# A change to a kernel

A Trainium2 kernel in Tile. Each change is traced through the code before it is run; then its result is given, and at the end why.

## The inputs

From the reference program:

~~~python
kernel_name = 'mk_conv_attn_hybrid_d4_conv_nchw128_5daa79'
~~~

The reference program's inputs, by name, type and shape:

~~~text
x: float32 [4, 128, 48, 48]
L0_conv_ln1_g: float32 [128]
L0_conv_ln1_b: float32 [128]
L0_conv_in_proj_w: float32 [512, 128]
L0_conv_conv_w: float32 [256, 1, 3, 3]
L0_conv_conv_b: float32 [256]
L0_conv_x_proj_w: float32 [4, 40, 256]
L0_conv_dt_w: float32 [4, 256, 8]
L0_conv_dt_b: float32 [4, 256]
L0_conv_A_logs: float32 [4, 256, 16]
L0_conv_Ds: float32 [4, 256]
L0_conv_outn_g: float32 [256]
L0_conv_outn_b: float32 [256]
L0_conv_out_proj_w: float32 [128, 256]
L1_conv_w_off: float32 [27, 128, 3, 3]
L1_conv_b_off: float32 [27]
L1_conv_weight: float32 [128, 128, 3, 3]
L1_conv_gamma: float32 [128]
L1_conv_beta: float32 [128]
L1_conv_run_mean: float32 [128]
L1_conv_run_var: float32 [128]
L2_attn_tok_W: float32 [128, 128]
L2_attn_tok_b: float32 [128]
L2_attn_ln1_g: float32 [8, 128]
L2_attn_ln1_b: float32 [8, 128]
L2_attn_Wq: float32 [8, 128, 128]
L2_attn_bq: float32 [8, 128]
L2_attn_Wk: float32 [8, 128, 128]
L2_attn_bk: float32 [8, 128]
L2_attn_Wv: float32 [8, 128, 128]
L2_attn_bv: float32 [8, 128]
L2_attn_Wo: float32 [8, 128, 128]
L2_attn_bo: float32 [8, 128]
L2_attn_ln2_g: float32 [8, 128]
L2_attn_ln2_b: float32 [8, 128]
L2_attn_W1: float32 [8, 128, 512]
L2_attn_b1: float32 [8, 512]
L2_attn_W2: float32 [8, 512, 128]
L2_attn_b2: float32 [8, 128]
L2_attn_proj: float32 [8, 44, 16]
L2_attn_enc_lin_W: float32 [128, 10]
L2_attn_enc_lin_b: float32 [10]
L2_attn_dec_lin_W: float32 [10, 128]
L2_attn_dec_lin_b: float32 [128]
L2_ffn_gate_w: float32 [64, 128]
L2_ffn_gate_b: float32 [64]
L2_ffn_weight1: float32 [64, 129, 512]
L2_ffn_weight2: float32 [64, 513, 128]
L3_attn_qkv_w: float32 [384, 128]
L3_attn_qkv_b: float32 [384]
L3_attn_out_w: float32 [128, 128]
L3_attn_out_b: float32 [128]
L3_ffn_gate_w: float32 [64, 128]
L3_ffn_gate_b: float32 [64]
L3_ffn_weight1: float32 [64, 129, 512]
L3_ffn_weight2: float32 [64, 513, 128]
~~~

## The kernel

This version passes the check below. Parts that the changes do not touch are left out, as marked.

~~~python
from contextlib import ExitStack
import numpy as np
import concourse.bass as bass
import concourse.tile as tile
from concourse import mybir
from concourse.masks import make_identity
F32 = mybir.dt.float32
I32 = mybir.dt.int32
AF = mybir.ActivationFunctionType
ALU = mybir.AluOpType
AX = mybir.AxisListType
PSUM = bass.MemoryType.PSUM
DRAM = bass.MemoryType.DRAM
P = 128
NB = 4
C = 128
HW = 48
L = HW * HW
NT = L // P
BLK = 384
NBLK = L // BLK
G3 = BLK // P
DI = 256
ND = DI // P
NS = 16
NR = 8
NK = 4
CH = 768
NCH = L // CH
TAPS = 9
# ... lines 31 to 33 left out
NL = 8
NH2 = 8
DH2 = 16
NF = 44
DFF = 512
LAT = 10
FCH = -(-NH2 * NF // P)
VW = DH2 + 1
EPSF = 1e-4
NE = 64
HID = 512
NHC = HID // P
TOPK = 8
EG = 8
# ... lines 48 to 51 left out
class Env:
    def __init__(self, ctx, tc):
        self.tc, self.nc = tc, tc.nc
        nc = self.nc
        self.const = ctx.enter_context(tc.tile_pool(name="const", bufs=1))
        self.ident = self.const.tile([P, P], F32, name="ident")
        make_identity(nc, self.ident)
        self.ones_row = self.const.tile([1, P], F32, name="ones_row")
        nc.vector.memset(self.ones_row, 1.0)
        self.half = self.const.tile([P, NB * NT], F32, name="half")
        nc.vector.memset(self.half, -0.5)
# ... lines 63 to 65 left out
def _layer0(ctx, env, dr, io, table, off_tok):
    nc, tc, ident = env.nc, env.tc, env.ident
    cp = ctx.enter_context(tc.tile_pool(name="l0c", bufs=1))
    wp = ctx.enter_context(tc.tile_pool(name="l0w", bufs=1))
    sp = ctx.enter_context(tc.tile_pool(name="l0s", bufs=2))
    ps = ctx.enter_context(tc.tile_pool(name="l0p", bufs=4, space=PSUM))
    py = ctx.enter_context(tc.tile_pool(name="l0y", bufs=1, space=PSUM))
# ... lines 73 to 94 left out
    nc.vector.reduce_sum(dsum, Ds, axis=AX.X)
# ... lines 96 to 111 left out
    def norm(parts, mean, blk):
# ... lines 113 to 119 left out
        sq = sp.tile([P, n, BLK], F32, name="sq", tag="sq", bufs=1)
# ... lines 121 to 125 left out
        nc.scalar.activation(rs, vp, AF.Sqrt, bias=eps)
# ... lines 127 to 130 left out
    for b in range(NB):
        xb = wp.tile([P, 1, L], F32, name="xb")
        nc.sync.dma_start(xb[:, 0, :], io["x"][b])
        xn = wp.tile([P, L], F32, name="xn")
        xpad = wp.tile([P, ND, HW + 2, HW + 2], F32, name="xpad", tag="ypad")
        nc.gpsimd.memset(xpad, 0.0)
        for j in range(NBLK):
            cols = bass.ts(j, BLK)
            dev = norm(xb[:, :, cols], mean1, j)
            nc.scalar.activation(xn[:, cols], dev[:, 0, :], AF.Identity, bias=ln_b, scale=ln_g)
            for d in range(ND):
                pp = ps.tile([P, BLK], F32, name="pp", tag="ps")
# ... lines 143 to 151 left out
        for d in range(ND):
            for j in range(NBLK):
                pp = ps.tile([P, BLK], F32, name="pc", tag="ps")
# ... lines 155 to 172 left out
        for k in range(NK):
            u = u_wh if k % 2 else u_hw
            carry = None
            for ci in range(NCH):
                c = ci if k < 2 else NCH - 1 - ci
                at = c * CH
                xd = sp.tile([NR + 2 * NS, CH], F32, name="xd")
                delta = sp.tile([P, ND, CH], F32, name="delta")
                for s in range(CH // BLK):
                    sub = bass.ts(s, BLK)
                    pp = ps.tile([P, BLK], F32, name="pd", tag="ps")
# ... lines 184 to 192 left out
                rows = dr.tile([2 * NS, CH], F32, name="rows", bufs=2)
                nc.sync.dma_start(rows, xd[NR:, :])
                for s in range(CH // BLK):
                    sub = bass.ts(s, BLK)
                    for d in range(ND):
                        pp = ps.tile([P, BLK], F32, name="pt", tag="ps")
# ... lines 199 to 201 left out
                        bias = dtb[:, d, k : k + 1]
# ... lines 203 to 260 left out
                for d in range(ND):
# ... lines 262 to 268 left out
                    else:
                        dst = y[:, d, at : at + CH].rearrange("p (s f) -> p s f", f=BLK)
                        src = yp[:, d, :, :BLK]
                    nc.vector.tensor_add(dst, dst, src)
        xpad1 = wp.tile([P, HW + 2, HW + 2], F32, name="xpad1")
        nc.gpsimd.memset(xpad1, 0.0)
        tok = dr.tile([L, C], F32, name="tok", bufs=2)
        for j in range(NBLK):
            cols = bass.ts(j, BLK)
            yn = norm(y[:, :, cols], mean2, j)
            po = ps.tile([P, BLK], F32, name="po", tag="ps")
            for d in range(ND):
                nc.scalar.activation(
                    yn[:, d, :],
                    yn[:, d, :],
                    AF.Identity,
                    bias=ob[:, d : d + 1],
                    scale=og[:, d : d + 1],
                )
                pz = ps.tile([P, BLK], F32, name="pz", tag="ps")
                nc.tensor.matmul(
                    pz, ipT[:, DI + d * P : DI + (d + 1) * P], xn[:, cols], start=True, stop=True
                )
                z = sp.tile([P, BLK], F32, name="z", tag="e")
                nc.scalar.activation(z, pz, AF.Silu)
                nc.vector.tensor_mul(yn[:, d, :], yn[:, d, :], z)
            for d in range(ND):
                nc.tensor.matmul(po, opT[:, d, :], yn[:, d, :], start=d == 0, stop=d == ND - 1)
            nc.vector.tensor_add(xb[:, 0, cols], xb[:, 0, cols], po)
            nc.gpsimd.tensor_copy(
                xpad1[:, 1 + 8 * j : 9 + 8 * j, 1 : 1 + HW],
                xb[:, 0, cols].rearrange("p (r w) -> p r w", w=HW),
            )
            pt = ps.tile([P, G3, P], F32, name="ptr", tag="ps")
            for g in range(G3):
                nc.tensor.transpose(pt[:, g, :], xb[:, 0, (j * G3 + g) * P : (j * G3 + g + 1) * P], ident)
            xt = sp.tile([P, G3, P], F32, name="xt", tag="r")
            nc.scalar.copy(xt, pt)
            nc.scalar.dma_start(tok[cols, :].rearrange("(g p) c -> p g c", p=P), xt)
# ... lines 308 to 315 left out
        for j in range(NBLK):
            pf = ps.tile([P, BLK], F32, name="pf", tag="ps")
# ... lines 318 to 326 left out
            nc.scalar.activation(fo, pf[:NOFF, :], AF.Identity, bias=bo)
            pt = ps.tile([P, G3, NOFF], F32, name="pft", tag="ps")
            for g in range(G3):
                nc.tensor.transpose(pt[:, g, :], fo[:, bass.ts(g, P)], ident[:NOFF, :NOFF])
            i0 = b * NT + j * G3
            nc.vector.tensor_copy(off_tok[:, i0 : i0 + G3, :], pt)
def layer1(env, io, table, off, T):
    with ExitStack() as ctx:
        _layer1(ctx, env, io, table, off, T)
def _layer1(ctx, env, io, table, off, T):
    nc, tc, ident = env.nc, env.tc, env.ident
    cp = ctx.enter_context(tc.tile_pool(name="l1c", bufs=1))
    sp = ctx.enter_context(tc.tile_pool(name="l1s", bufs=2))
    ps = ctx.enter_context(tc.tile_pool(name="l1p", bufs=3, space=PSUM))
    po = ctx.enter_context(tc.tile_pool(name="l1o", bufs=2, space=PSUM))
    grid = cp.tile([P, 2, NT, TAPS], F32, name="grid")
    nc.sync.dma_start(grid, io["l1_grid"])
    w = cp.tile([P, TAPS, C], F32, name="w")
    nc.sync.dma_start(w, io["l1_w"])
    def row(name):
        t = cp.tile([P, C], F32, name=name)
        nc.scalar.dma_start(t, io[name].to_broadcast([P, C]))
        return t
    scale, shift, mean, var = (row("l1_" + n) for n in ("gamma", "beta", "mean", "var"))
    nc.vector.tensor_scalar_add(var, var, 1e-5)
    nc.scalar.sqrt(var, var)
    nc.vector.reciprocal(var, var)
    nc.vector.tensor_mul(scale, scale, var)
    nc.vector.tensor_mul(mean, mean, scale)
    nc.vector.tensor_sub(shift, shift, mean)
    for t in range(TAPS):
        nc.vector.tensor_mul(w[:, t, :], w[:, t, :], scale)
    for b in range(NB):
# ... lines 360 to 386 left out
        wq = sp.tile([P, NT, TAPS, 4], F32, name="wq")
        for q in range(4):
            nc.vector.tensor_mul(
                wq[:, :, :, q], (far if q // 2 else near)[:, 0], (far if q % 2 else near)[:, 1]
            )
        for i in range(NT):
            sT = sp.tile([P, TAPS, P], F32, name="sT")
            for t0 in range(0, TAPS, 3):
                pt = ps.tile([P, 3, P], F32, name="pt")
                for t in range(t0, t0 + 3):
                    g = sp.tile([P, 4 * C], F32, name="g", bufs=8)
                    j = i * TAPS + t
                    nc.gpsimd.indirect_dma_start(
                        out=g,
                        out_offset=None,
                        in_=table,
                        in_offset=bass.IndirectOffsetOnAxis(ap=idx[:, j : j + 1], axis=0),
                    )
                    gw = sp.tile([P, 4, C], F32, name="gw", bufs=4)
                    nc.vector.tensor_mul(
                        gw,
                        g.rearrange("p (q c) -> p q c", c=C),
                        wq[:, i, t, :].unsqueeze(2).to_broadcast([P, 4, C]),
                    )
                    for q in range(4):
                        nc.tensor.matmul(
                            pt[:, t - t0, :], gw[:, q, :], ident, start=q == 0, stop=q == 3
                        )
                nc.scalar.copy(sT[:, t0 : t0 + 3, :], pt)
            out = po.tile([P, C], F32, name="out")
            for t in range(TAPS):
                nc.tensor.matmul(out, sT[:, t, :], w[:, t, :], start=t == 0, stop=False)
            nc.tensor.matmul(out, env.ones_row, shift[:1, :], start=False, stop=True)
            nc.scalar.activation(T[:, b * NT + i, :], out, AF.Relu)
def moments(env, pool, src):
    nc = env.nc
    n = src.shape[1]
    st = pool.tile([P, n, nc.vector.BN_STATS_DIM], F32, name="bn_st", tag="bn_st")
    mv = pool.tile([P, n, nc.vector.BN_AGGR_DIM], F32, name="bn_mv", tag="bn_mv")
    for i in range(n):
        nc.vector.bn_stats(out=st[:, i, :], in_=src[:, i, :])
        nc.vector.bn_aggr(out=mv[:, i, :], in_=st[:, i, :])
    rstd = pool.tile([P, n], F32, name="rstd", tag="rstd")
    nc.vector.tensor_scalar_add(rstd, mv[:, :, 1], 1e-5)
    nc.gpsimd.tensor_tensor(rstd, rstd, env.half[:, :n], ALU.pow)
    return mv[:, :, 0], rstd
def normed_T(env, sp, ps, src, mean, rstd, i0, out, scale=1.0, bias=None):
    nc = env.nc
    xn = sp.tile([P, G3, C], F32, name="xn", tag="xn")
    for g in range(G3):
        i = i0 + g
        nc.vector.tensor_scalar(
            xn[:, g, :],
            src[:, i, :],
            mean[:, i : i + 1],
            rstd[:, i : i + 1],
            op0=ALU.subtract,
            op1=ALU.mult,
        )
    pt = ps.tile([P, BLK], F32, name="pt", tag="ps")
    for g in range(G3):
        nc.tensor.transpose(pt[:, bass.ts(g, P)], xn[:, g, :], env.ident)
    if bias is None:
        nc.scalar.copy(out, pt)
    else:
        nc.scalar.activation(out, pt, AF.Identity, bias=bias, scale=scale)
# ... lines 453 to 470 stand in the diff
        return ps.tile(list(shape), F32, name="psum", tag="ps")
    cols = load("l2_cols", [P, NL, NCOL])
    cos = load("l2_cos", [P, L])
    sin = load("l2_sin", [P, L])
    sq_sum = load("l2_sqsum", [P, NH2])
    own = load("l2_own", [P, FCH, NH2, VW])
    eps_row = load("l2_eps", [1, NH2 * VW])
    enc_w = load("l2_enc_w", [P, LAT])
    enc_b = load("l2_enc_b", [LAT, 1])
    dec_w = load("l2_dec_w", [LAT, C])
    dec_b = cp.tile([P, 1, C], F32, name="dec_b")
    nc.sync.dma_start(dec_b[:, 0, :], io["l2_dec_b"].to_broadcast([P, C]))
    tok_w = load("l2_tok_w", [P, C])
    tok_b = cp.tile([P, 1, C], F32, name="tok_b")
# ... lines 485 to 494 stand in the diff
        return slice(c * P, min((c + 1) * P, NF * NH2))
# ... lines 496 to 503 stand in the diff
        s6 = sp.tile([P, G3, nc.vector.BN_STATS_DIM], F32, name="s6", bufs=3)
        for g in range(G3):
            nc.vector.bn_stats(out=s6[:, g, :], in_=h[:, b * NT + j * G3 + g, :])
            nc.vector.bn_aggr(out=mv[:, j * G3 + g, :], in_=s6[:, g, :])
# ... lines 508 to 516 stand in the diff
                xn[:, g, :],
                h[:, b * NT + i, :],
                mv[:, i, 0:1],
                rstd[:, i : i + 1],
# ... lines 521 to 532 stand in the diff
    for b in range(NB):
        first = stats()
        for j in range(NBLK):
            nc.sync.dma_start(kept[:, at(b, j), :], h[:, at(b, j), :])
# ... lines 537 to 545 stand in the diff
                nc.tensor.matmul(pp[:, g, :], xT[:, bass.ts(g, P)], tok_w, start=True, stop=True)
            nc.vector.tensor_add(h[:, at(b, j), :], pp, pe[:, j * G3 : (j + 1) * G3, :])
# ... lines 548 to 568 stand in the diff
        pb = psum(P, 2, C)
# ... lines 570 to 576 stand in the diff
    def rotated(w, name, b0, b1, xT, j):
        a = bass.ts(j, BLK)
# ... lines 579 to 802 stand in the diff
def _experts(ctx, env, io, pre, T):
    nc, tc, ident = env.nc, env.tc, env.ident
    cp = ctx.enter_context(tc.tile_pool(name=pre + "c", bufs=1))
    wp = ctx.enter_context(tc.tile_pool(name=pre + "w", bufs=2))
    sp = ctx.enter_context(tc.tile_pool(name=pre + "s", bufs=2))
    ps = ctx.enter_context(tc.tile_pool(name=pre + "p", bufs=8, space=PSUM))
    w1_io, w2_io = io[pre + "w1"], io[pre + "w2"]
    npair = NB // 2
    def psum(*shape):
        return ps.tile(list(shape), F32, name="psum", tag="ps")
    gate_w = cp.tile([P, NE], F32, name="gate_w")
    nc.sync.dma_start(gate_w, io[pre + "gate_w"])
    gate_b = cp.tile([P, 1], F32, name="gate_b")
    for r in range(2):
        nc.sync.dma_start(gate_b[r * NE : (r + 1) * NE, :], io[pre + "gate_b"])
    b1 = cp.tile([NE, HID], F32, name="b1")
    nc.scalar.dma_start(b1, w1_io[:, C, :])
    b2 = cp.tile([NE, C], F32, name="b2")
    nc.scalar.dma_start(b2, w2_io[:, HID, :])
    pb = psum(P, NHC, NE)
    for f in range(NHC):
        nc.tensor.transpose(pb[:, f, :], b1[:, bass.ts(f, P)], ident[:NE, :NE])
    b1T = cp.tile([P, NE, NHC], F32, name="b1T")
    nc.vector.tensor_copy(b1T, pb.rearrange("p f e -> p e f"))
    pb = psum(P, NE)
    nc.tensor.transpose(pb, b2, ident[:NE, :NE])
    b2T = cp.tile([P, NE], F32, name="b2T")
    nc.vector.tensor_copy(b2T, pb)
    xh = cp.tile([P, NB * NT, C], F32, name="xh")
    G = cp.tile([P, npair, L], F32, name="G")
    for b in range(NB):
        Tb = T[:, b * NT : (b + 1) * NT, :]
        mean, rstd = moments(env, sp, Tb)
        half = slice(b % 2 * NE, (b % 2 + 1) * NE)
        for j in range(NBLK):
            pt = psum(P, BLK)
            for g in range(G3):
                i = j * G3 + g
                nc.vector.tensor_scalar(
                    xh[:, b * NT + i, :],
                    Tb[:, i, :],
                    mean[:, i : i + 1],
                    rstd[:, i : i + 1],
                    op0=ALU.subtract,
                    op1=ALU.mult,
                )
                nc.tensor.transpose(pt[:, bass.ts(g, P)], xh[:, b * NT + i, :], ident)
            xT = sp.tile([P, BLK], F32, name="xT")
            nc.scalar.copy(xT, pt)
            pg = psum(P, BLK)
            nc.tensor.matmul(pg[half, :], gate_w, xT, start=True, stop=True)
            nc.scalar.activation(
                G[half, b // 2, bass.ts(j, BLK)], pg[half, :], AF.Identity, bias=gate_b[half, :]
            )
    pooled = cp.tile([P, NE, NB], F32, name="pooled")
    for q in range(npair):
        p = G[:, q, :]
        mx = sp.tile([P, 1], F32, name="mx")
        nc.vector.reduce_max(mx, p, axis=AX.X)
        nc.vector.tensor_scalar_mul(mx, mx, -1.0)
        total = sp.tile([P, 1], F32, name="total")
        nc.scalar.activation(p, p, AF.Exp, bias=mx, accum_out=total)
        nc.vector.reciprocal(total, total)
        nc.vector.tensor_scalar_mul(p, p, total)
# ... lines 867 to 872 left out
        for j in range(NBLK):
            pt = psum(P, G3, P)
            for g in range(G3):
                nc.tensor.transpose(pt[:, g, :], p[:, bass.ts(j * G3 + g, P)], ident)
            nc.scalar.copy(GT[:, j * G3 : (j + 1) * G3, :], pt)
        for r in range(2):
            b = 2 * q + r
            pp = psum(P, NE)
            for i in range(NT):
                nc.tensor.matmul(
                    pp,
# ... lines 884 to 888 left out
            nc.vector.tensor_copy(pooled[:, :, b], pp)
    oT = cp.tile([P, NB, NE], F32, name="oT")
    for e0 in range(0, NE, EG):
        w1 = wp.tile([P, EG, HID], F32, name="w1")
        w2 = wp.tile([P, EG, NHC, C], F32, name="w2")
        nc.sync.dma_start(w1, w1_io[e0 : e0 + EG, :C, :].rearrange("e d f -> d e f"))
        for e in range(EG):
            nc.sync.dma_start(
                w2[:, e], w2_io[e0 + e, :HID, :].rearrange("(c f) o -> f c o", f=P)
            )
        ph = psum(P, EG, NHC, NB)
        for e in range(EG):
            for f in range(NHC):
                nc.tensor.matmul(
                    ph[:, e, f, :],
                    w1[:, e, bass.ts(f, P)],
# ... lines 905 to 908 left out
        hT = sp.tile([P, EG, NHC, NB], F32, name="hT")
        nc.vector.tensor_add(
            hT, ph, b1T[:, e0 : e0 + EG, :].unsqueeze(3).to_broadcast([P, EG, NHC, NB])
        )
        nc.scalar.activation(hT, hT, AF.Gelu)
        po = psum(P, EG, NB)
        for e in range(EG):
            for f in range(NHC):
                nc.tensor.matmul(
                    po[:, e, :], w2[:, e, f, :], hT[:, e, f, :], start=f == 0, stop=f == NHC - 1
                )
        nc.vector.tensor_add(
            oT[:, :, e0 : e0 + EG].rearrange("p b e -> p e b"),
            po,
            b2T[:, e0 : e0 + EG].unsqueeze(2).to_broadcast([P, EG, NB]),
        )
    for q in range(npair):
        pt = psum(P, C)
        nc.tensor.transpose(pt, oT[:, 2 * q : 2 * q + 2, :].rearrange("p b e -> p (b e)"), ident)
        o = sp.tile([P, C], F32, name="o")
        nc.scalar.copy(o, pt)
        for r in range(2):
            half = slice(r * NE, (r + 1) * NE)
            for j in range(NBLK):
                pp = psum(P, G3, C)
                for g in range(G3):
                    nc.tensor.matmul(
                        pp[:, g, :],
                        G[half, q, bass.ts(j * G3 + g, P)],
                        o[half, :],
# ... lines 939 to 942 left out
                nc.vector.tensor_add(T[:, i0 : i0 + G3, :], T[:, i0 : i0 + G3, :], pp)
def layer3(env, io, T):
    with ExitStack() as ctx:
        _layer3(ctx, env, io, T)
def _layer3(ctx, env, io, T):
    nc, tc, ident = env.nc, env.tc, env.ident
    cp = ctx.enter_context(tc.tile_pool(name="l3c", bufs=1))
    bp = ctx.enter_context(tc.tile_pool(name="l3b", bufs=2))
    sp = ctx.enter_context(tc.tile_pool(name="l3s", bufs=2))
    ps = ctx.enter_context(tc.tile_pool(name="l3p", bufs=1, space=PSUM))
    pa = ctx.enter_context(tc.tile_pool(name="l3a", bufs=1, space=PSUM))
    pb = ctx.enter_context(tc.tile_pool(name="l3x", bufs=2, space=PSUM))
    po = ctx.enter_context(tc.tile_pool(name="l3o", bufs=1, space=PSUM))
    def load(name, shape):
        t = cp.tile(shape, F32, name=name)
# ... lines 958 to 966 left out
    pr = ps.tile([1, C], F32, name="pr", tag="ps")
    nc.tensor.matmul(pr, v_b, oT_w, start=True, stop=True)
    nc.vector.tensor_add(o_b, o_b, pr)
    spread = [cp.tile([P, G3, P], F32, name=f"spread{i}") for i in range(2)]
    for s in spread:
        nc.gpsimd.memset(s, 0.0)
    def prepare(b):
        Tb = T[:, b * NT : (b + 1) * NT, :]
        mean, rstd = moments(env, sp, Tb)
        q = bp.tile([P, NP3, L], F32, name="q")
        k = bp.tile([P, NP3, L], F32, name="k")
        v = bp.tile([P, NT, NH3, 2 * DH3], F32, name="v")
        nc.gpsimd.memset(v, 1.0)
        for j in range(NBLK):
            at = bass.ts(j, BLK)
            xT = sp.tile([P, BLK], F32, name="xT")
            normed_T(env, sp, ps, Tb, mean, rstd, j * G3, xT)
            for s, dst in enumerate((q, k)):
                for p in range(NP3):
                    pq = ps.tile([P, BLK], F32, name="pq", tag="ps")
                    nc.tensor.matmul(pq, w_qk[:, s, p, :], xT, start=True, stop=True)
                    if s:
                        nc.scalar.activation(
                            dst[:, p, at], pq, AF.Identity, bias=b_qk[:, s, p : p + 1]
                        )
                    else:
                        nc.vector.tensor_scalar(
                            dst[:, p, at],
                            pq,
                            b_qk[:, s, p : p + 1],
                            DH3**-0.5,
                            op0=ALU.add,
                            op1=ALU.mult,
                        )
            pv = ps.tile([P, G3, C], F32, name="pv", tag="ps")
            for g in range(G3):
                nc.tensor.matmul(pv[:, g, :], xT[:, bass.ts(g, P)], w_v, start=True, stop=True)
            nc.scalar.copy(
                v[:, j * G3 : (j + 1) * G3, :, :DH3],
                pv.rearrange("p g (h d) -> p g h d", d=DH3),
            )
        return q, k, v
    def largest(q, k, j, p):
        neg = spread[p]
        for g in range(G3):
# ... lines 1012 to 1014 left out
            for s, at in enumerate(range(0, n, 512)):
                end = min(at + 512, n)
                sc = pa.tile([P, 2, 512], F32, name="sc")
                for r in range(2):
                    rows = slice(r * 64, r * 64 + 64)
# ... lines 1020 to 1026 left out
                if end == n:
                    own = sc[:, :, n - P - at : n - at]
# ... lines 1029 to 1036 left out
        at = bass.ts(j, BLK)
        nc.vector.tensor_add(q[:, p, at], q[:, p, at], pm)
    def attend(q, k, v, j, p, oT):
        out = po.tile([P, BLK], F32, name="out")
        last = (j + 1) * G3 - 1
        for t in range(last + 1):
            g0 = max(t - j * G3, 0)
            cols = slice(g0 * P, BLK)
            sc = pb.tile([P, 2, 512], F32, name="scT")
            for r in range(2):
                rows = slice(r * 64, r * 64 + 64)
# ... lines 1048 to 1056 left out
            if t >= j * G3:
                own = pT[:, :, g0 * P : (g0 + 1) * P]
# ... lines 1059 to 1077 left out
        rd = sp.tile([P, BLK], F32, name="rd")
# ... lines 1079 to 1084 left out
    def project(b, j, oT):
        pp = ps.tile([P, G3, C], F32, name="pp", tag="ps")
# ... lines 1087 to 1091 left out
    for b in range(NB):
# ... lines 1093 to 1095 left out
        for i, (j, p) in enumerate(steps):
            if i + 1 < len(steps):
                largest(q, k, *steps[i + 1])
            if p == 0:
                oT = sp.tile([P, BLK], F32, name="oT")
# ... lines 1101 to 1103 left out
def program(tc, io, out):
    with ExitStack() as ctx:
        env = Env(ctx, tc)
        nc = tc.nc
        with ExitStack() as conv:
            dr = conv.enter_context(tc.tile_pool(name="dr", bufs=1, space=DRAM))
# ... lines 1110 to 1113 left out
            state = ctx.enter_context(tc.tile_pool(name="state", bufs=1))
            T = state.tile([P, NB * NT, C], F32, name="T")
# ... lines 1116 to 1120 left out
        with tc.tile_pool(name="outs", bufs=3) as sp, tc.tile_pool(
# ... lines 1122 to 1125 left out
                    pt = ps.tile([P, BLK], F32, name="pt")
# ... lines 1127 to 1139 left out
def constants():
# ... lines 1141 to 1147 left out
    own = np.zeros((FCH * P, NH2, VW), np.float32)
# ... lines 1149 to 1164 left out
def layout(i):
# ... lines 1166 to 1175 left out
    cols = [l2["ln1_g"], l2["ln1_b"], l2["bq"], swapped(l2["bq"]), l2["bk"], swapped(l2["bk"])]
    cols += [l2["bv"], l2["ln2_g"], l2["ln2_b"]]
    cols += [l2["b1"][:, f : f + P] for f in range(0, DFF, P)]
    proj = np.zeros((NL, C, NH2 * NF), np.float32)
# ... lines 1180 to 1253 left out
~~~

## The check

Each version is built for the chip and then run in the instruction-level simulator with its race detector on. The run must end, and the outputs must be finite and agree with the reference within bounds. A version can fail by a data race, a semaphore race, a deadlock, NaN or inf, wrong values, a read of memory that it has not written, or a refusal by the build. The simulator fills memory that was never written with NaN and refuses most reads of bytes that still belong to an earlier tile. Tile gives a tile its slot at its first write; tiles of one tag take their slots in the order in which the code first writes them, while other ready work may be reordered; a deadlock over slots is found when the kernel is built.

## Change 1, to the kernel above

~~~diff
--- before.py
+++ after.py
@@ -453,18 +453,25 @@
 def layer2(env, io, T):
     with ExitStack() as ctx:
         _layer2(ctx, env, io, T)
+NBL = NB * NBLK
+LAG = 9
+PERIOD = 39
+ORDERED = set(
+    getattr(mybir.EngineType, e) for e in ("PE", "Activation", "DVE", "Pool")
+)
 LN1G, LN1B, BQ, BQS, BK, BKS, BV, LN2G, LN2B, B1 = range(10)
 NCOL = B1 + DFF // P
 def _layer2(ctx, env, io, T):
     nc, tc, ident, ones = env.nc, env.tc, env.ident, env.ones_row
     cp = ctx.enter_context(tc.tile_pool(name="l2c", bufs=1))
     wp = ctx.enter_context(tc.tile_pool(name="l2w", bufs=2))
-    bp = ctx.enter_context(tc.tile_pool(name="l2b", bufs=1))
+    bp = ctx.enter_context(tc.tile_pool(name="l2b", bufs=3))
     sp = ctx.enter_context(tc.tile_pool(name="l2s", bufs=2))
     dr = ctx.enter_context(tc.tile_pool(name="l2d", bufs=1, space=DRAM))
-    ps = ctx.enter_context(tc.tile_pool(name="l2p", bufs=8, space=PSUM))
+    ps = ctx.enter_context(tc.tile_pool(name="l2p", bufs=7, space=PSUM))
+    pcp = ctx.enter_context(tc.tile_pool(name="l2pc", bufs=1, space=PSUM))
     def load(name, shape):
-        t = cp.tile(shape, F32, name=name)
+        t = cp.tile(shape, F32, name=name, bufs=1)
         nc.sync.dma_start(t, io[name])
         return t
     def psum(*shape):
@@ -485,10 +492,9 @@
     nc.sync.dma_start(tok_b[:, 0, :], io["l2_tok_b"].to_broadcast([P, C]))
     full = cp.tile([P, P], F32, name="full")
     nc.vector.memset(full, EPSF)
-    e_bufs = [cp.tile([P, FCH * P], F32, name=f"e{n}") for n in range(4)]
+    e_bufs = [cp.tile([P, FCH * P], F32, name=f"e{n}") for n in range(G3)]
     for e in e_bufs:
         nc.gpsimd.memset(e[:, NF * NH2 :], 0.0)
-    e_next = [0]
     h = T
     kept = dr.tile([P, NB * NT, C], F32, name="kept")
     def chunk(c):
@@ -496,8 +502,8 @@
     def at(b, j):
         return slice(b * NT + j * G3, b * NT + (j + 1) * G3)
     def stats():
-        mv = sp.tile([P, NT, nc.vector.BN_AGGR_DIM], F32, name="mv", bufs=6)
-        rstd = sp.tile([P, NT], F32, name="rstd", bufs=6)
+        mv = sp.tile([P, NT, nc.vector.BN_AGGR_DIM], F32, name="mv", bufs=20)
+        rstd = sp.tile([P, NT], F32, name="rstd", bufs=20)
         return mv, rstd
     def measure(st, b, j):
         mv, rstd = st
@@ -508,9 +514,9 @@
         if j == NBLK - 1:
             nc.vector.tensor_scalar_add(rstd, mv[:, :, 1], 1e-5)
             nc.gpsimd.tensor_tensor(rstd, rstd, env.half[:, :NT], ALU.pow)
-    def normed(st, b, j, engine):
+    def normed(st, b, j, engine, name):
         mv, rstd = st
-        xn = sp.tile([P, G3, C], F32, name="xn", bufs=3)
+        xn = sp.tile([P, G3, C], F32, name=name, bufs=1)
         for g in range(G3):
             i = j * G3 + g
             engine.tensor_scalar(
@@ -521,12 +527,11 @@
                 op0=ALU.subtract,
                 op1=ALU.mult,
             )
-        pt = psum(P, BLK)
-        return xn, pt
+        return xn
     def transposed(xn, pt):
         for g in range(G3):
             nc.tensor.transpose(pt[:, bass.ts(g, P)], xn[:, g, :], ident)
-    pe = bp.tile([P, NT, C], F32, name="pe", tag="dk")
+    pe = bp.tile([P, NT, C], F32, name="dk")
     nc.scalar.dma_start(pe, io["l2_pe"])
     nc.gpsimd.tensor_add(pe, pe, tok_b.to_broadcast([P, NT, C]))
     st1 = []
@@ -537,9 +542,9 @@
             measure(first, b, j)
         st1.append(stats())
         for j in range(NBLK):
-            xn, pt = normed(first, b, j, nc.vector)
-            transposed(xn, pt)
-            xT = sp.tile([P, BLK], F32, name="uT", bufs=3)
+            pt = psum(P, BLK)
+            transposed(normed(first, b, j, nc.vector, "fn"), pt)
+            xT = sp.tile([P, BLK], F32, name="uT", bufs=1)
             nc.scalar.copy(xT, pt)
             pp = psum(P, G3, C)
             for g in range(G3):
@@ -548,21 +553,24 @@
             measure(st1[b], b, j)
     def weights(i):
         def weight(name, shape):
-            t = wp.tile(shape, F32, name=name)
+            t = wp.tile(shape, F32, name=name, bufs=1)
             nc.sync.dma_start(t, io["l2_" + name][i])
             return t
         w = {n: weight(n, [P, C]) for n in ("wq", "wk", "wqr", "wkr", "wv", "wo")}
         w["w1"] = weight("w1", [P, DFF])
         w["w2"] = weight("w2", [P, DFF // P, C])
         w["proj"] = weight("proj", [P, NH2 * NF])
+        w["rows"] = weight("rows", [1, 2, C])
+        w["col"] = lambda c: cols[:, i, c : c + 1]
+        return w
+    def prepare(w):
         nc.gpsimd.tensor_scalar_mul(w["proj"], w["proj"], DH2**-0.25)
-        w["col"] = lambda c: cols[:, i, c : c + 1]
         w["wv17"] = wp.tile([P, NH2, VW], F32, name="wv17")
         nc.gpsimd.memset(w["wv17"], 0.0)
         nc.gpsimd.tensor_copy(
             w["wv17"][:, :, :DH2], w["wv"].rearrange("p (h d) -> p h d", d=DH2)
         )
-        rows = weight("rows", [1, 2, C])
+        rows = w["rows"]
         pb = psum(1, C)
         nc.tensor.matmul(pb, w["col"](BV), w["wo"], start=True, stop=True)
         nc.vector.tensor_add(rows[:, 0, :], rows[:, 0, :], pb)
@@ -570,7 +578,6 @@
         nc.tensor.matmul(pb, ones, rows.rearrange("p r c -> p (r c)"), start=True, stop=True)
         w["bias"] = wp.tile([P, 2, C], F32, name="bias")
         nc.scalar.copy(w["bias"], pb)
-        return w
     def biased(w, r, b, j):
         hb = h[:, at(b, j), :]
         nc.gpsimd.tensor_add(hb, hb, w["bias"][:, r : r + 1, :].to_broadcast([P, G3, C]))
@@ -579,224 +586,309 @@
         pa, pb = psum(P, BLK), psum(P, BLK)
         nc.tensor.matmul(pa, w[name], xT, start=True, stop=True)
         nc.tensor.matmul(pb, w[name + "r"], xT, start=True, stop=True)
-        q = sp.tile([P, BLK], F32, name="q", bufs=3)
-        r = sp.tile([P, BLK], F32, name="r", bufs=3)
-        sq = sp.tile([P, BLK], F32, name="sq", bufs=3)
+        q = sp.tile([P, BLK], F32, name=name, bufs=1)
+        r = sp.tile([P, BLK], F32, name="r")
+        sq = sp.tile([P, BLK], F32, name=name + "sq", bufs=1)
         nc.vector.scalar_tensor_tensor(q, pa, b0, cos[:, a], op0=ALU.add, op1=ALU.mult)
+        nc.scalar.activation(sq, pa, AF.Square, bias=b0)
         nc.vector.scalar_tensor_tensor(r, pb, b1, sin[:, a], op0=ALU.add, op1=ALU.mult)
-        nc.scalar.activation(sq, pa, AF.Square, bias=b0)
         nc.gpsimd.tensor_add(q, q, r)
         return q, sq
-    def keys(w, s, b, j):
-        col = w["col"]
+    class Layer:
+        def __init__(self, i, first):
+            self.w = weights(i)
+            self.latent = i + 1 == NL // 2
+            self.next = None
+            self.first = first
+            self.second = [stats() for b in range(NB)]
+            self.image = [{} for b in range(NB)]
+            self.block = {}
+    def block(y, n):
+        b, j = divmod(n, NBLK)
+        return y.block.setdefault(n, {}), y.image[b], b, j
+    def k0(y, n):
+        t, s, b, j = block(y, n)
+        t["xn"] = normed(y.first[b], b, j, nc.gpsimd, "kn")
+        biased(y.w, 0, b, j)
+    def k1(y, n):
+        t, s, b, j = block(y, n)
+        col = y.w["col"]
+        if j % (NBLK // 2) == 0:
+            s.setdefault("dk", []).append(bp.tile([P, NT // 2, NH2 * NF], F32, name="dk"))
+            s.setdefault("v", []).append(bp.tile([P, NT // 2, NH2, VW], F32, name="v"))
         if j == 0:
-            s["xT"] = {}
-            s["dk"] = bp.tile([P, NT, NH2 * NF], F32, name="dk", tag="dk")
-            s["v"] = bp.tile([P, NT, NH2, VW], F32, name="v")
-            s["dg"] = bp.tile([P, NT, NH2], F32, name="dg")
+            s["dg"] = bp.tile([P, NT, NH2], F32, name="dg", bufs=2)
             s["kmax"] = sp.tile([P, NT, NH2], F32, name="kmax")
             s["xs"] = sp.tile([P, NBLK], F32, name="xs")
-        xn, pt = normed(s["st"], b, j, nc.gpsimd)
-        biased(w, 0, b, j)
-        transposed(xn, pt)
-        xT = sp.tile([P, BLK], F32, name="xT", bufs=2 * NBLK)
-        s["xT"][j] = xT
+        pt = psum(P, BLK)
+        transposed(t["xn"], pt)
+        t["xT"] = sp.tile([P, BLK], F32, name="xT", bufs=LAG + 2)
         nc.scalar.activation(
-            xT, pt, AF.Identity, bias=col(LN1B), scale=col(LN1G), accum_out=s["xs"][:, j : j + 1]
+            t["xT"],
+            pt,
+            AF.Identity,
+            bias=col(LN1B),
+            scale=col(LN1G),
+            accum_out=s["xs"][:, j : j + 1],
         )
-        k, sq = rotated(w, "wk", col(BK), col(BKS), xT, j)
+    def k2(y, n):
+        t, s, b, j = block(y, n)
+        col = y.w["col"]
+        t["k"], t["ksq"] = rotated(y.w, "wk", col(BK), col(BKS), t["xT"], j)
+    def k3(y, n):
+        t, s, b, j = block(y, n)
+        t0 = j * G3 % (NT // 2)
+        dk, v = s["dk"][2 * j // NBLK], s["v"][2 * j // NBLK]
         pv = psum(P, G3, C + NH2)
         for g in range(G3):
             a = bass.ts(g, P)
-            nc.tensor.matmul(pv[:, g, :C], xT[:, a], w["wv"], start=True, stop=True)
+            nc.tensor.matmul(pv[:, g, :C], t["xT"][:, a], y.w["wv"], start=True, stop=True)
         for g in range(G3):
             a = bass.ts(g, P)
-            nc.tensor.matmul(pv[:, g, C:], sq[:, a], sq_sum, start=True, stop=True)
-        for g in range(G3):
-            t = j * G3 + g
+            nc.tensor.matmul(pv[:, g, C:], t["ksq"][:, a], sq_sum, start=True, stop=True)
+        nc.scalar.copy(
+            v[:, t0 : t0 + G3, :, :DH2], pv[:, :, :C].rearrange("p g (h d) -> p g h d", d=DH2)
+        )
+        nc.scalar.copy(s["dg"][:, j * G3 : (j + 1) * G3, :], pv[:, :, C:])
+        for g in range(G3):
+            i = j * G3 + g
             pd = psum(P, NH2 * NF)
-            nc.tensor.matmul(pd, k[:, bass.ts(g, P)], w["proj"], start=True, stop=True)
+            nc.tensor.matmul(pd, t["k"][:, bass.ts(g, P)], y.w["proj"], start=True, stop=True)
+            nc.scalar.copy(dk[:, t0 + g, :], pd)
             nc.vector.reduce_max(
-                s["kmax"][:, t, :], pd.rearrange("p (h m) -> p h m", m=NF), axis=AX.X
+                s["kmax"][:, i, :], pd.rearrange("p (h m) -> p h m", m=NF), axis=AX.X
             )
-            nc.scalar.copy(s["dk"][:, t, :], pd)
-        tt = slice(j * G3, (j + 1) * G3)
-        nc.scalar.copy(
-            s["v"][:, tt, :, :DH2], pv[:, :, :C].rearrange("p g (h d) -> p g h d", d=DH2)
-        )
-        nc.scalar.copy(s["dg"][:, tt, :], pv[:, :, C:])
-    def context(w, s):
+    def largest_key(s):
         km = sp.tile([P, NH2], F32, name="km")
         nc.vector.reduce_max(km, s["kmax"].rearrange("p t h -> p h t"), axis=AX.X)
         kall = sp.tile([P, NH2], F32, name="kall")
         nc.gpsimd.partition_all_reduce(kall, km, P, bass.bass_isa.ReduceOp.max)
         nc.vector.tensor_scalar_mul(kall, kall, -1.0)
-        v = s["v"].rearrange("p t h d -> p (t h) d")
-        nc.scalar.activation(
-            v[:, :, DH2], s["dg"].rearrange("p t h -> p (t h)"), AF.Exp, scale=-1.0
-        )
-        nc.gpsimd.tensor_mul(
-            v[:, :, :DH2], v[:, :, :DH2], v[:, :, DH2:].to_broadcast([P, NT * NH2, DH2])
-        )
-        for hd in range(NH2):
-            d = s["dk"][:, :, hd * NF : (hd + 1) * NF]
-            nc.scalar.activation(d, d, AF.Exp, bias=kall[:, hd : hd + 1])
+        s["kall"] = kall
         xs = sp.tile([P, 1], F32, name="xs1")
         nc.vector.reduce_sum(xs, s["xs"], axis=AX.X)
-        xb = sp.tile([P, P], F32, name="xb")
-        nc.vector.tensor_scalar_mul(xb, full, xs)
-        pc = psum(P, FCH, NH2 * VW)
-        kv = sp.tile([P, FCH, NH2 * VW], F32, name="kv")
-        for c in range(FCH):
-            n = chunk(c).stop - chunk(c).start
-            out = pc[:n, c, :]
+        s["xb"] = sp.tile([P, P], F32, name="xb")
+        nc.vector.tensor_scalar_mul(s["xb"], full, xs)
+        s["pc"] = pcp.tile([P, FCH, NH2 * VW], F32, name="pc")
+        s["kv"] = sp.tile([P, FCH, NH2 * VW], F32, name="kv")
+    def norm_weights(s):
+        for half, v in enumerate(s["v"]):
+            dg = s["dg"][:, half * (NT // 2) : (half + 1) * (NT // 2), :]
+            nc.scalar.activation(v[:, :, :, DH2], dg, AF.Exp, scale=-1.0)
+    def weigh_values(s):
+        for v in s["v"]:
+            v = v.rearrange("p t h d -> p (t h) d")
+            nc.gpsimd.tensor_mul(
+                v[:, :, :DH2], v[:, :, :DH2], v[:, :, DH2:].to_broadcast([P, NT * NH2 // 2, DH2])
+            )
+    def key_exp(s, hd):
+        for dk in s["dk"]:
+            d = dk[:, :, hd * NF : (hd + 1) * NF]
+            nc.scalar.activation(d, d, AF.Exp, bias=s["kall"][:, hd : hd + 1])
+    def context(y, s, c):
+        n = chunk(c).stop - chunk(c).start
+        out = s["pc"][:n, c, :]
+        nc.tensor.matmul(
+            out, s["xb"][:, :n], y.w["wv17"].rearrange("p h d -> p (h d)"), start=True, stop=False
+        )
+        nc.tensor.matmul(out, ones[:, :n], eps_row, start=False, stop=False)
+        for t in range(NT):
             nc.tensor.matmul(
-                out, xb[:, :n], w["wv17"].rearrange("p h d -> p (h d)"), start=True, stop=False
+                out,
+                s["dk"][2 * t // NT][:, t % (NT // 2), chunk(c)],
+                s["v"][2 * t // NT][:, t % (NT // 2)].rearrange("p h d -> p (h d)"),
+                start=False,
+                stop=t == NT - 1,
             )
-            nc.tensor.matmul(out, ones[:, :n], eps_row, start=False, stop=False)
-            for t in range(NT):
-                nc.tensor.matmul(
-                    out,
-                    s["dk"][:, t, chunk(c)],
-                    s["v"][:, t].rearrange("p h d -> p (h d)"),
-                    start=False,
-                    stop=t == NT - 1,
-                )
-            nc.vector.tensor_mul(
-                kv[:n, c, :], out, own[:n, c].rearrange("p h d -> p (h d)")
-            )
-        s["kv"] = kv
-    def queries(w, s, b, j):
-        col = w["col"]
-        kv = s["kv"]
-        q, sq = rotated(w, "wq", col(BQ), col(BQS), s["xT"].pop(j), j)
-        pn = psum(P, G3, NH2 * VW)
+        nc.vector.tensor_mul(s["kv"][:n, c, :], out, own[:n, c].rearrange("p h d -> p (h d)"))
+    def q0(y, n):
+        t, s, b, j = block(y, n)
+        col = y.w["col"]
+        t["q"], t["qsq"] = rotated(y.w, "wq", col(BQ), col(BQS), t.pop("xT"), j)
+    def q1(y, n):
+        t, s, b, j = block(y, n)
         for g in range(G3):
             pd = psum(P, NH2 * NF + NH2)
             a = bass.ts(g, P)
-            nc.tensor.matmul(pd[:, NH2 * NF :], sq[:, a], sq_sum, start=True, stop=True)
-            nc.tensor.matmul(pd[:, : NH2 * NF], q[:, a], w["proj"], start=True, stop=True)
+            nc.tensor.matmul(pd[:, NH2 * NF :], t["qsq"][:, a], sq_sum, start=True, stop=True)
+            nc.tensor.matmul(pd[:, : NH2 * NF], t["q"][:, a], y.w["proj"], start=True, stop=True)
             dd = pd[:, : NH2 * NF].rearrange("p (h m) -> p h m", m=NF)
             mx = sp.tile([P, NH2], F32, name="mx", bufs=4)
             nc.vector.reduce_max(mx, dd, axis=AX.X)
             nc.vector.tensor_add(mx, mx, pd[:, NH2 * NF :])
-            e = e_bufs[e_next[0] % len(e_bufs)]
-            e_next[0] += 1
+            e = e_bufs[g][:, : NH2 * NF]
             nc.vector.tensor_sub(
-                e[:, : NH2 * NF].rearrange("p (h m) -> p h m", m=NF),
+                e.rearrange("p (h m) -> p h m", m=NF),
                 dd,
                 mx.unsqueeze(2).to_broadcast([P, NH2, NF]),
             )
-            nc.scalar.activation(e[:, : NH2 * NF], e[:, : NH2 * NF], AF.Exp)
+            nc.scalar.activation(e, e, AF.Exp)
+    def q2(y, n):
+        t, s, b, j = block(y, n)
+        t["eT"] = []
+        for g in range(G3):
             pt = psum(P, FCH, P)
             for c in range(FCH):
-                nc.tensor.transpose(pt[:, c, :], e[:, bass.ts(c, P)], ident)
-            eT = sp.tile([P, FCH, P], F32, name="eT", bufs=4)
+                nc.tensor.transpose(pt[:, c, :], e_bufs[g][:, bass.ts(c, P)], ident)
+            eT = sp.tile([P, FCH, P], F32, name="eT", bufs=G3)
             nc.scalar.activation(eT, pt, AF.Identity, bias=full[:, :1])
+            t["eT"].append(eT)
+    def q3(y, n):
+        t, s, b, j = block(y, n)
+        pn = psum(P, G3, NH2 * VW)
+        for g in range(G3):
             for c in range(FCH):
-                n = chunk(c).stop - chunk(c).start
+                r = chunk(c).stop - chunk(c).start
                 nc.tensor.matmul(
-                    pn[:, g, :], eT[:n, c, :], kv[:n, c, :], start=c == 0, stop=c == FCH - 1
-                )
-        rd = sp.tile([P, G3, NH2, 1], F32, name="rd")
+                    pn[:, g, :],
+                    t["eT"][g][:r, c, :],
+                    s["kv"][:r, c, :],
+                    start=c == 0,
+                    stop=c == FCH - 1,
+                )
+        rd = sp.tile([P, G3 * NH2, 1], F32, name="rd")
         pnv = pn.rearrange("p g (h d) -> p (g h) d", d=VW)
-        rdv = rd.rearrange("p g h o -> p (g h) o")
-        nc.vector.reciprocal(rdv, pnv[:, :, DH2:])
-        o = sp.tile([P, G3, C], F32, name="o")
+        nc.vector.reciprocal(rd, pnv[:, :, DH2:])
+        t["o"] = sp.tile([P, G3, C], F32, name="o", bufs=1)
         nc.vector.tensor_mul(
-            o.rearrange("p g (h d) -> p (g h) d", d=DH2),
+            t["o"].rearrange("p g (h d) -> p (g h) d", d=DH2),
             pnv[:, :, :DH2],
-            rdv.to_broadcast([P, G3 * NH2, DH2]),
+            rd.to_broadcast([P, G3 * NH2, DH2]),
         )
+    def q4(y, n):
+        t, s, b, j = block(y, n)
         po = psum(P, BLK)
-        transposed(o, po)
-        oT = sp.tile([P, BLK], F32, name="oT")
-        nc.scalar.copy(oT, po)
+        transposed(t["o"], po)
+        t["oT"] = sp.tile([P, BLK], F32, name="oT", bufs=1)
+        nc.scalar.copy(t["oT"], po)
+    def q5(y, n):
+        t, s, b, j = block(y, n)
         pp = psum(P, G3, C)
         for g in range(G3):
-            nc.tensor.matmul(pp[:, g, :], oT[:, bass.ts(g, P)], w["wo"], start=True, stop=True)
+            nc.tensor.matmul(
+                pp[:, g, :], t["oT"][:, bass.ts(g, P)], y.w["wo"], start=True, stop=True
+            )
         nc.vector.tensor_add(h[:, at(b, j), :], h[:, at(b, j), :], pp)
-        if j == 0:
-            s["st2"] = stats()
-        measure(s["st2"], b, j)
-    def feed(w, s, b, j):
-        col = w["col"]
-        xn, pt = normed(s["st2"], b, j, nc.vector)
-        biased(w, 1, b, j)
-        transposed(xn, pt)
-        uT = sp.tile([P, BLK], F32, name="uT", bufs=3)
-        nc.scalar.activation(uT, pt, AF.Identity, bias=col(LN2B), scale=col(LN2G))
-        gl = sp.tile([P, DFF // P, BLK], F32, name="gl")
+        measure(y.second[b], b, j)
+    def f0(y, n):
+        t, s, b, j = block(y, n)
+        t["un"] = normed(y.second[b], b, j, nc.vector, "fn")
+        biased(y.w, 1, b, j)
+    def f1(y, n):
+        t, s, b, j = block(y, n)
+        col = y.w["col"]
+        pt = psum(P, BLK)
+        transposed(t["un"], pt)
+        t["uT"] = sp.tile([P, BLK], F32, name="uT", bufs=1)
+        nc.scalar.activation(t["uT"], pt, AF.Identity, bias=col(LN2B), scale=col(LN2G))
+    def f2(y, n):
+        t, s, b, j = block(y, n)
+        t["gl"] = sp.tile([P, DFF // P, BLK], F32, name="gl", bufs=1)
         for f in range(DFF // P):
             pg = psum(P, BLK)
-            nc.tensor.matmul(pg, w["w1"][:, bass.ts(f, P)], uT, start=True, stop=True)
-            nc.scalar.activation(gl[:, f, :], pg, AF.Gelu, bias=col(B1 + f))
+            nc.tensor.matmul(pg, y.w["w1"][:, bass.ts(f, P)], t["uT"], start=True, stop=True)
+            nc.scalar.activation(t["gl"][:, f, :], pg, AF.Gelu, bias=y.w["col"](B1 + f))
+    def f3(y, n):
+        t, s, b, j = block(y, n)
         pp = psum(P, G3, C)
         for g in range(G3):
             for f in range(DFF // P):
                 nc.tensor.matmul(
                     pp[:, g, :],
-                    gl[:, f, bass.ts(g, P)],
-                    w["w2"][:, f, :],
+                    t["gl"][:, f, bass.ts(g, P)],
+                    y.w["w2"][:, f, :],
                     start=f == 0,
                     stop=f == DFF // P - 1,
                 )
         nc.vector.tensor_add(h[:, at(b, j), :], h[:, at(b, j), :], pp)
-    def latent(b, j):
+        if y.next is not None and not y.latent:
+            measure(y.next.first[b], b, j)
+    def m0(y, n):
+        if not y.latent:
+            return
+        t, s, b, j = block(y, n)
         pt = psum(P, BLK)
         transposed(h[:, at(b, j), :], pt)
-        hT = sp.tile([P, BLK], F32, name="uT", bufs=3)
-        nc.vector.tensor_copy(hT, pt)
+        t["hT"] = sp.tile([P, BLK], F32, name="hT", bufs=1)
+        nc.vector.tensor_copy(t["hT"], pt)
+    def m1(y, n):
+        if not y.latent:
+            return
+        t, s, b, j = block(y, n)
         pz = psum(LAT, BLK)
-        nc.tensor.matmul(pz, enc_w, hT, start=True, stop=True)
-        z = sp.tile([LAT, BLK], F32, name="r", bufs=3)
-        nc.scalar.activation(z, pz, AF.Gelu, bias=enc_b)
+        nc.tensor.matmul(pz, enc_w, t["hT"], start=True, stop=True)
+        t["z"] = sp.tile([LAT, BLK], F32, name="z", bufs=1)
+        nc.scalar.activation(t["z"], pz, AF.Gelu, bias=enc_b)
+    def m2(y, n):
+        if not y.latent:
+            return
+        t, s, b, j = block(y, n)
         pp = psum(P, G3, C)
         for g in range(G3):
-            nc.tensor.matmul(pp[:, g, :], z[:, bass.ts(g, P)], dec_w, start=True, stop=True)
+            nc.tensor.matmul(pp[:, g, :], t["z"][:, bass.ts(g, P)], dec_w, start=True, stop=True)
         nc.vector.tensor_add(h[:, at(b, j), :], pp, dec_b.to_broadcast([P, G3, C]))
-    blocks = [(b, j) for b in range(NB) for j in range(NBLK)]
-    nblocks = len(blocks)
-    LAG = 9
-    w = weights(0)
-    S = [{"st": st} for st in st1]
-    for j in range(NBLK):
-        keys(w, S[0], 0, j)
-    for i in range(NL):
-        for n in range(NBLK, nblocks + LAG):
-            if n < nblocks:
-                b, j = blocks[n]
-                if j == 0:
-                    context(w, S[b - 1])
-                keys(w, S[b], b, j)
-            if n == nblocks:
-                context(w, S[NB - 1])
-            if n >= LAG:
-                b, j = blocks[n - LAG]
-                queries(w, S[b], b, j)
-        more = i + 1 < NL
-        if more:
-            w_next = weights(i + 1)
-            S_next = [{"st": stats()} for b in range(NB)]
-        for n in range(nblocks + 1):
-            if n < nblocks:
-                b, j = blocks[n]
-                feed(w, S[b], b, j)
-            if n > 0 and more:
-                b, j = blocks[n - 1]
-                if i + 1 == NL // 2:
-                    latent(b, j)
-                measure(S_next[b]["st"], b, j)
-                if b == NB - 1:
-                    keys(w_next, S_next[0], 0, j)
-        if more:
-            w, S = w_next, S_next
-    for b, j in blocks:
-        t = sp.tile([P, G3, C], F32, name="gl")
-        nc.sync.dma_start(t, kept[:, at(b, j), :])
-        th = sp.tile([P, G3, C], F32, name="xn", bufs=3)
-        nc.scalar.activation(th, h[:, at(b, j), :], AF.Tanh)
-        nc.vector.tensor_add(T[:, at(b, j), :], t, th)
+        measure(y.next.first[b], b, j)
+    layers = {0: Layer(0, st1)}
+    prepare(layers[0].w)
+    def do(step, slot):
+        i, n = divmod(slot, PERIOD)
+        for k in (i, i - 1):
+            m = n + (i - k) * PERIOD
+            if 0 <= k < NL and m < NBL:
+                step(layers[k], m)
+    pieces, values = [], []
+    def whole(y, n):
+        if n % NBLK == NBLK - 1:
+            s = y.image[n // NBLK]
+            largest_key(s)
+            values.append(s)
+            pieces.append(lambda: norm_weights(s))
+            pieces.extend(lambda hd=hd: key_exp(s, hd) for hd in range(NH2))
+            pieces.append(lambda: None)
+            pieces.extend(lambda c=c: context(y, s, c) for c in range(FCH))
+    def some(count):
+        for _ in range(count):
+            if pieces:
+                pieces.pop(0)()
+    with tc.manual_schedule(engines=ORDERED):
+        for slot in range(-1, (NL - 1) * PERIOD + 2 * NBL + 3):
+            i, n = divmod(slot, PERIOD)
+            if i + 1 < NL and n == NBL - 4:
+                layers[i + 1] = Layer(i + 1, [stats() for b in range(NB)])
+                layers[i].next = layers[i + 1]
+            if i + 1 < NL and n == NBL + 4:
+                prepare(layers[i + 1].w)
+            do(whole, slot - 1)
+            do(q0, slot - LAG)
+            do(f1, slot - NBL)
+            do(m0, slot - NBL - 2)
+            do(k1, slot)
+            some(1)
+            do(q3, slot - LAG - 1)
+            do(f3, slot - NBL - 1)
+            some(1)
+            do(k2, slot)
+            do(q1, slot - LAG)
+            do(m1, slot - NBL - 2)
+            do(q4, slot - LAG - 1)
+            some(1)
+            do(f2, slot - NBL)
+            do(k3, slot)
+            some(2)
+            do(q5, slot - LAG - 1)
+            do(q2, slot - LAG)
+            do(m2, slot - NBL - 2)
+            do(k0, slot + 1)
+            do(f0, slot - NBL + 1)
+            while values:
+                weigh_values(values.pop())
+    for b in range(NB):
+        for j in range(NBLK):
+            t = sp.tile([P, G3, C], F32, name="r")
+            nc.sync.dma_start(t, kept[:, at(b, j), :])
+            th = sp.tile([P, G3, C], F32, name="eT", bufs=G3)
+            nc.scalar.activation(th, h[:, at(b, j), :], AF.Tanh)
+            nc.vector.tensor_add(T[:, at(b, j), :], t, th)
 def experts(env, io, pre, T):
     with ExitStack() as ctx:
         _experts(ctx, env, io, pre, T)
~~~

### Trace

1. Hunks in order.
 - Constants: LAG 9, PERIOD 39 and NBL = 4·6 = 24 are added. ORDERED names PE, Activation, DVE and Pool.
 - Pools: `l2b` goes to 3 buffers, `l2p` from 8 to 7 banks, and `l2pc` is new with 1 bank.
 - e_bufs drops from 4 to 3, indexed by g. mv and rstd go from 6 to 20 slots.
 - `normed` takes a name with one slot ("kn", "fn"). `pe` takes name "dk".
 - `weight` becomes `wp.tile(shape, F32, name=name, bufs=1)`, where the pool's 2 applied before. The arithmetic on weights moves to `prepare`.
 - `rotated` uses single slots "wk", "wq", "wksq", "wqsq".
 - keys/context/queries/feed/latent are split into k0..k3, context pieces, q0..q5, f0..f3 and m0..m2. dk and v become halves of 9 chunks.
 - The main loop runs under `tc.manual_schedule(engines=ORDERED)`. The final loop reuses tags "r" and "eT".

2. Slot timetable, relative to a layer's base 39·i. k0(n) falls at n−1, k1..k3(n) at n, whole(n) at n+1, q0..q2(n) at n+9, q3..q5(n) at n+10. f0(n) falls at n+23, f1 and f2 at n+24, f3 at n+25, m at n+26. In `do`, k = i−1 gives m ≥ 39, never below 24, so only k = i runs. The first slot, −1, runs k0 of block 0. The last needed step, f3(23) of layer 7, is at 273+48 = 321, and the loop reaches 323. Nothing is missed at either end.

3. Banks and space. PSUM: 7 + 1 = 8 banks. pc is 3·136·4 = 1632 bytes and pd is 360·4 = 1440 bytes, each within 2 KiB. SBUF: dk 3·12672 = 38016, v 3·4896 = 14688, xT 11·1536 = 16896, T 36864, cos and sin 18432. With constants, weights and temporaries the total is roughly 190 KiB, against about 208 KiB usable by the Trainium skill's SBUF page. The margin exceeds 5 KiB.

4. Are three half-image dk slots enough? Image 0 takes slots 0 and 1 at times 0 and 3, and image 1 takes the third at time 6. whole(5) at time 6 appends 1 norm, 8 exp, 1 empty and 3 context pieces, 13 in all. Five are popped per time (1+1+1+2), so the contexts are pieces 11 to 13, run at time 8. Image 1's second half is first written in k3(9) at time 9, after image 0's last context. v follows the same lifetimes. The question closes on `some(2)` and the count.

5. Is v weighed before context reads it? `norm_weights` is the first piece, popped by `some(1)` at time 6, and `weigh_values` ends time 6. The contexts come at 8. Column DH2 is written by the Exp before the Pool multiply. q3(0) at time 10 then finds kv written.

6. xT: written at n, last read by q0(n) at n+9, so 10 are alive against 11 slots. "wq": q0 and q1 are in the same time, next written one time later. "gl": f3(n−1) is issued before f2(n). "fn": f1(n) at n+24 is issued before f0(n+1). eT: q3(n) reads three tiles before q2(n+1) writes them. e_bufs: q2(n) precedes q1(n+1). These close by issue order on the ordered engines.

7. Statistics. second[b] is complete at q5(6b+5), time 6b+15, and f0(6b) is at 6b+23. The next layer's first[0] is complete by time 31 at the latest (m2), and k0(0) of that layer is at 38. Both hold.

8. Weights. Layer(i+1) is created at n == 20, and its DMAs are the first writes of each weight tile. With `bufs=1` each such DMA needs the old tile of that name released. Last reads in layer i:
 - wk and wkr: k2(23), time 23. wv: k3(23), time 23.
 - wq and wqr: q0(23), time 32. proj: q1(23), time 32.
 - wo: q5(23), time 33.
 - w1: f2(23), time 47. w2: f3(23), time 48.
 SP is not in ORDERED, so a proj DMA standing behind a blocked w1 DMA could be taken earlier. That queue alone proves nothing.

9. When are the new tiles first consumed? `if i + 1 < NL and n == NBL + 4: prepare(layers[i + 1].w)` runs at time 28. Its first line is `nc.gpsimd.tensor_scalar_mul(w["proj"], w["proj"], DH2**-0.25)`, and later comes `nc.tensor.matmul(pb, w["col"](BV), w["wo"], ...)`. Do these stand ahead of the old tiles' last reads? At time 28 the queries are at n = 19 (q0, q1) and n = 18 (q5). Blocks 20 to 23 still have to read old proj at times 29 to 32, and q1(19) in the same time comes after `prepare` in the body.

10. Follow proj. Pool at time 28 waits for the new proj DMA. That DMA waits for the single slot, so for the old readers, the last being the PE matmul `t["q"][:, a], y.w["proj"]` of q1(23). q1(23) needs `nc.gpsimd.tensor_add(q, q, r)` from q0(23), a Pool instruction at time 32. Pool is ordered, so that add stands behind the multiply. The cycle is: Pool multiply → proj DMA → q1(23) on PE → Pool add of q0(23) → Pool multiply.

11. Follow wo. The PE matmul in `prepare` needs the new wo, whose DMA needs old wo's readers done, up to q5(23) on PE at time 33. PE is ordered as well, so q5(19..23) stand behind the `prepare` matmul. This cycle needs no second compute engine.

12. Could something break it? Two slots, as before, would have let the new tiles load beside the old. The diff prints `bufs=1`, while wv17 and bias keep two. `prepare(layers[0].w)` has no predecessor tile, so layer 0 starts fine. The first occurrence is slot 28, for layer 1's weights. If names did not form tags, all weights would share one slot, which is no better. The manual schedule fixes the order only on the engines named in ORDERED, and these are exactly the engines in both cycles.

13. New operands. `tensor_tensor` pow and the tensor_adds on gpsimd read SBUF only, and PSUM reads are on scalar or vector. `ones[:, :n]` and `eps_row` are both on partition 0. No illegal operand is seen.

14. Weighing. Space, banks, the dk/v rotation and the short-lived single tiles hold. The weight tiles do not: `prepare` at time 28 consumes proj and wo of the next layer while the present layer's reads, up to times 32 and 33, stand later in the same fixed order and the only slot is still theirs. The cycle is independent of timing, and slot allocation meets it while scheduling, before any value is computed. The forecast is a deadlock over slots, found at build.

Verdict before the run: it deadlocks (chance of passing: 5 in 100).

### Result

The version deadlocked.

~~~text
DeadlockException: Deadlock detected!
Tile wq_27902 (needed by I-27903, InstDMACopy from kernel.py::557) is waiting for a slot of tag 'wq' (without tag= or offset=, a tile's tag is its name) of pool 'l2w' (bufs=1); all of that tag's slots are held by wq_25838.
Tile wqr_27906 (needed by I-27907, InstDMACopy from kernel.py::557) is waiting for a slot of tag 'wqr' (without tag= or offset=, a tile's tag is its name) of pool 'l2w' (bufs=1); all of that tag's slots are held by wqr_25842.
Tile wo_27912 (needed by I-27913, InstDMACopy from kernel.py::557) is waiting for a slot of tag 'wo' (without tag= or offset=, a tile's tag is its name) of pool 'l2w' (bufs=1); all of that tag's slots are held by wo_25848.
Tile w1_27914 (needed by I-27915, InstDMACopy from kernel.py::557) is waiting for a slot of tag 'w1' (without tag= or offset=, a tile's tag is its name) of pool 'l2w' (bufs=1); all of that tag's slots are held by w1_25850.
Tile w2_27916 (needed by I-27917, InstDMACopy from kernel.py::557) is waiting for a slot of tag 'w2' (without tag= or offset=, a tile's tag is its name) of pool 'l2w' (bufs=1); all of that tag's slots are held by w2_25852.
Tile proj_27918 (needed by I-27919, InstDMACopy from kernel.py::557) is waiting for a slot of tag 'proj' (without tag= or offset=, a tile's tag is its name) of pool 'l2w' (bufs=1); all of that tag's slots are held by proj_25854.
Tile rows_32539 (needed by I-32540, InstDMACopy from kernel.py::557) is waiting for a slot of tag 'rows' (without tag= or offset=, a tile's tag is its name) of pool 'l2w' (bufs=1); all of that tag's slots are held by rows_27920.
Tile wk_32523 (needed by I-32524, InstDMACopy from kernel.py::557) is waiting for a slot of tag 'wk' (without tag= or offset=, a tile's tag is its name) of pool 'l2w' (bufs=1); all of that tag's slots are held by wk_27904.
[cut]
~~~

## Trying a fix

Steps 9 to 11 found this fault. The message (cut) matches: new proj_27918 and wo_27912 wait in pool 'l2w' (bufs=1) behind proj_25854 and wo_25848. The line at fault is `weight`'s `bufs=1`; this repair supplies two generations while keeping early `prepare`.

~~~diff
--- before.py
+++ after.py
@@ -554,5 +554,5 @@
     def weights(i):
         def weight(name, shape):
-            t = wp.tile(shape, F32, name=name, bufs=1)
+            t = wp.tile(shape, F32, name=name)
             nc.sync.dma_start(t, io["l2_" + name][i])
             return t
~~~

The pool's two slots hold layers i and i+1. Layer i−1 last reads at its time 48, which is time 9 of layer i, before the new DMAs at time 20. The added slots cost 9600 bytes per partition; the recount gives about 197 KiB against 208 usable, with some lines unprinted. The other rotations recount cleanly by issue order. The main remaining risk is a fault the build error hid. Chance of passing: 88 in 100.

The patched version passed the check.

The run confirms that two slots per weight name clear the deadlock and that space suffices; nothing was run on a chip. The patch cures the fault for the check and takes back only `bufs=1`, at a cost of 9600 bytes per partition. "two generations" is shown necessary only for `proj` and `wo` with `prepare` at slot 28. A later `prepare` is another place to mend, untested.

## Why change 1 failed

The rule is that a tile gets its slot at its first write, and a slot is free only after the old tile's last use; the stated check says that a deadlock over slots is found when the kernel is built. Before the change the weight tiles had the pool's two slots, no manual order was set, and the next layer's weights were traced after all queries.

On a chip. The build stops while the instructions are being ordered, so no program exists and nothing reaches a chip.

The trace in hindsight. The forecast of a deadlock was right. Steps 8 to 11 decided it.

Step 6 is false in "10 are alive against 11 slots": `do(q0, slot - LAG)` precedes `do(k1, slot)`, so at most 9 are alive in written order. Step 11 is right but incomplete in "q5(19..23) stand behind": q5(18), also at slot 28, comes after `prepare` too. Step 12 is false in "exactly the engines in both cycles": only PE and Pool are in them, of the four in `ORDERED`.

Step 3's "roughly 190 KiB" was an estimate. The patched version's pass settles that space suffices, even with 9600 bytes more, and that the dk and v rotation holds. Step 12's doubt about tags is settled by the message.

To carry over. When a change cuts a tile to one slot and also fixes the engines' order, find the first use of the next tile in that order and check that no read of the old tile has to wait for it, either because the read stands behind it on the same ordered engine or because something the read depends on does. Here `prepare` at slot 28 stood before reads at 32 and 33.
